# A change to a kernel

A Trainium2 kernel in Tile. Each change is traced through the code before it is run; then its result is given, and at the end why.

## The inputs

From the reference program:

~~~python
kernel_name = 'mk_conv_seq_d2_conv_nchw128_360a70'
~~~

The reference program's inputs, by name, type and shape:

~~~text
x: float32 [32, 128, 56, 56]
L0_conv_dw_kernel: float32 [128, 1, 7, 7]
L0_conv_dw_bias: float32 [128]
L0_conv_ln_gamma: float32 [128]
L0_conv_ln_beta: float32 [128]
L0_conv_Wg: float32 [128, 8]
L0_conv_bg: float32 [8]
L0_conv_W1: float32 [8, 128, 512]
L0_conv_b1: float32 [8, 512]
L0_conv_W2: float32 [8, 512, 128]
L0_conv_b2: float32 [8, 128]
L0_conv_layer_scale: float32 [128, 1, 1]
L1_conv_conv_w: float32 [64, 128, 3, 3]
L1_conv_bn1_g: float32 [64]
L1_conv_bn1_b: float32 [64]
L1_conv_bn1_m: float32 [64]
L1_conv_bn1_v: float32 [64]
L1_conv_cg1_w: float32 [4, 64, 1, 1]
L1_conv_cg1_b: float32 [4]
L1_conv_cgbn_g: float32 [4]
L1_conv_cgbn_b: float32 [4]
L1_conv_cgbn_m: float32 [4]
L1_conv_cgbn_v: float32 [4]
L1_conv_cg2_w: float32 [64, 4, 1, 1]
L1_conv_cg2_b: float32 [64]
L1_conv_tau: float32 [8, 1, 1]
~~~

## The kernel

This version passes the check below. Parts that the changes do not touch are left out, as marked.

~~~python
from contextlib import ExitStack
import concourse.bass as bass
import concourse.tile as tile
from concourse import mybir
from concourse._compat import with_exitstack
F32 = mybir.dt.float32
I32 = mybir.dt.int32
AF = mybir.ActivationFunctionType
ALU = mybir.AluOpType
AX = mybir.AxisListType
PSUM = bass.MemoryType.PSUM
DRAM = bass.MemoryType.DRAM
C = 128
H = W = 56
RP = 59
XL = 62 * RP + 6
NQ = H * RP
INT0 = 3 * RP + 3
NT = H // 2
E = 8
FF = 512
DD = 64
KF = 29
NPIX = H * W
P8 = 8
NB = H // P8
NP = NB * NB
NCB = NB + 1
PK = P8 * (P8 + 6)
CB = 8
BIG = 1.0e30
def interior(ap, h0, nh):
    at = INT0 + h0 * RP
    return ap[:, at : at + nh * RP].rearrange("p (h w) -> p h w", w=RP)[:, :, 0:W]
def rowbc(ap, n):
    return ap.rearrange("(o c) -> o c", o=1).broadcast_to([n, ap.shape[0]])
@with_exitstack
def conv_seq_kernel(ctx: ExitStack, tc: tile.TileContext, t: dict, out: bass.AP, dbg: dict):
    nc = tc.nc
    NI = t["xp"].shape[0]
    HI = NI // 2
    J = HI * NP
    cap = int(1.25 * (NI * NPIX) / E)
    NSLOT = E * cap
    assert NI % 4 == 0 and cap % 4 == 0
    const = ctx.enter_context(tc.tile_pool(name="const", bufs=1))
    route = ctx.enter_context(tc.tile_pool(name="route", bufs=1))
    route2 = ctx.enter_context(tc.tile_pool(name="route2", bufs=1))
    dram = ctx.enter_context(tc.tile_pool(name="dram", bufs=1, space=DRAM))
    banks = tc.tile_pool(name="psum", bufs=8, space=PSUM)
    psum = banks.__enter__()
    def bank(name):
        return psum.tile([128, 512], F32, tag="bank", name=name)
    def load(pool, name, shape, src, eng=None):
        s = pool.tile(shape, F32, name=name, tag=name)
        (eng or nc.sync).dma_start(out=s, in_=src)
        return s
    ident = load(const, "ident", [128, 128], t["ident"])
    ones = const.tile([128, 128], F32, name="ones")
    nc.vector.memset(ones, 1.0)
    eps6 = const.tile([128, 1], F32, name="eps6")
    nc.vector.memset(eps6, 1.0e-6)
    xf = dram.tile([J * 128, C], F32, name="xf")
    yf = dram.tile([NSLOT + 1, C], F32, name="yf")
    xfv = xf.rearrange("(j p) c -> p j c", p=128)
    gates = [route.tile([128, J], F32, name=f"gate{r}") for r in (1, 2)]
    rkey = tc.tile_pool(name="rkey", bufs=1)
    rk = rkey.__enter__()
    key = rk.tile([128, E, J], F32, name="key")
    firsts = [rk.tile([128, J], F32, name=f"first{r}") for r in (1, 2)]
    TG = 2 * NP
    with tc.tile_pool(name="a1", bufs=1) as a1, tc.tile_pool(name="a2", bufs=2) as a2, tc.tile_pool(
        name="a3", bufs=3
    ) as a3, tc.tile_pool(name="a4", bufs=4) as a4:
        dwbB = load(a1, "dwbB", [128, C], rowbc(t["dw_bias"], 128))
        gB = load(a1, "gB", [128, C], rowbc(t["ln_gamma"], 128))
        bB = load(a1, "bB", [128, C], rowbc(t["ln_beta"], 128))
        wg = load(a1, "wg", [C, 32], t["Wg"])
        bgB = load(a1, "bgB", [128, E], rowbc(t["bg"], 128))
        revi = load(a1, "revi", [128, E], rowbc(t["revi"], 128))
        def conv(g, c0, y):
            xt = a3.tile([PK, CB, 4 * NCB * NB], F32, name="xt")
            nc.sync.dma_start(out=xt, in_=t["x8"][g, c0 // CB])
            wt = a3.tile([PK, CB, 2, P8 * P8], F32, name="wt")
            nc.sync.dma_start(out=wt, in_=t["wt"][c0 // CB])
            xv = xt.rearrange("k c (h n q) -> k c h n q", h=2, n=2)
            for c4 in range(0, CB, 4):
                ps = bank("psa")
                for c in range(4):
                    for b in range(2):
                        for h in range(2):
                            nc.tensor.matmul(
                                ps[h * 64 : (h + 1) * 64, c * TG : (c + 1) * TG],
                                lhsT=wt[:, c4 + c, b, :],
                                rhs=xv[:, c4 + c, h, :, b * NB : b * NB + NP],
                                start=(b == 0),
                                stop=(b == 1),
                            )
                cs = slice(c0 + c4, c0 + c4 + 4)
                nc.vector.tensor_tensor(
                    out=y[:, :, cs],
                    in0=ps[:, : 4 * TG].rearrange("p (c t) -> p t c", c=4),
                    in1=dwbB[:, cs].unsqueeze(1).broadcast_to([128, TG, 4]),
                    op=ALU.add,
                )
        def block(g, y, lg, t0, n):
            yb = y[:, t0 : t0 + n, :]
            sd = a4.tile([128, n], F32, name="sd", tag="sd")
            nb = a4.tile([128, n], F32, name="nb", tag="nb")
            made = {}
            def stats():
                st = a2.tile([128, n, 6], F32, name="st", tag="st")
                for i in range(n):
                    nc.vector.bn_stats(out=st[:, i, :], in_=y[:, t0 + i, :])
                me, mo, qe, qo = (st[:, :, i] for i in (1, 4, 2, 5))
                df = a2.tile([128, n], F32, name="df", tag="df")
                nc.vector.tensor_tensor(out=df, in0=me, in1=mo, op=ALU.subtract)
                nc.vector.tensor_tensor(out=nb, in0=me, in1=mo, op=ALU.add)
                nc.vector.tensor_tensor(out=sd, in0=qe, in1=qo, op=ALU.add)
                nc.vector.scalar_tensor_tensor(
                    out=df, in0=df, scalar=C / 4.0, in1=df, op0=ALU.mult, op1=ALU.mult
                )
                nc.vector.tensor_tensor(out=sd, in0=sd, in1=df, op=ALU.add)
                nc.scalar.activation(sd, sd, AF.Sqrt, scale=1.0 / C, bias=eps6)
                nc.vector.reciprocal(sd, sd)
                nc.vector.scalar_tensor_tensor(
                    out=nb, in0=nb, scalar=-0.5, in1=sd, op0=ALU.mult, op1=ALU.mult
                )
            def norm():
                for i in range(n):
                    yi = y[:, t0 + i, :]
                    nc.scalar.activation(
                        yi, yi, AF.Identity, scale=sd[:, i : i + 1], bias=nb[:, i : i + 1]
                    )
                for w, op in ((gB, ALU.mult), (bB, ALU.add)):
                    nc.vector.tensor_tensor(
                        out=yb, in0=yb, in1=w.unsqueeze(1).broadcast_to([128, n, C]), op=op
                    )
                nc.scalar.dma_start(out=xfv[:, g * TG + t0 : g * TG + t0 + n, :], in_=yb)
            def across():
                made["yT"] = []
                for i0 in range(0, n, 4):
                    ni = min(4, n - i0)
                    pt = bank("pyt")
                    for i in range(ni):
                        nc.tensor.transpose(pt[:, i * 128 : (i + 1) * 128], y[:, t0 + i0 + i, :], ident)
                    yT = a4.tile([C, 512], F32, name="yT")
                    nc.scalar.copy(yT[:, : ni * 128], pt[:, : ni * 128])
                    made["yT"].append(yT)
            if n == 16:
                def logits():
                    pq = bank("plq")
                    for k in range(4):
                        nc.tensor.matmul(
                            pq[32 * k : 32 * (k + 1), :],
                            lhsT=wg,
                            rhs=made["yT"][k],
                            start=True,
                            stop=True,
                            tile_position=(0, 32 * k),
                        )
                    lq = made["lq"] = a2.tile([128, 512], F32, name="lq")
                    nc.scalar.copy(lq, pq)
                def back():
                    pl = bank("pl")
                    for i in range(4):
                        nc.tensor.transpose(
                            pl[:, i * 128 : (i + 1) * 128], made["lq"][:, i * 128 : (i + 1) * 128], ident
                        )
                    nc.vector.tensor_tensor(
                        out=lg[:, t0 : t0 + n, :].rearrange("p (k i) e -> p i k e", i=4),
                        in0=pl.rearrange("p (i k e) -> p i k e", i=4, k=4)[:, :, :, :E],
                        in1=bgB.unsqueeze(1).unsqueeze(1).broadcast_to([128, 4, 4, E]),
                        op=ALU.add,
                    )
            else:
                def logits():
                    pl = made["pl"] = bank("pl")
                    for i in range(n):
                        nc.tensor.matmul(
                            pl[:, i * E : (i + 1) * E],
                            lhsT=made["yT"][i // 4][:, i % 4 * 128 : (i % 4 + 1) * 128],
                            rhs=wg[:, :E],
                            start=True,
                            stop=True,
                        )
                def back():
                    nc.vector.tensor_tensor(
                        out=lg[:, t0 : t0 + n, :],
                        in0=made["pl"][:, : n * E].rearrange("p (t e) -> p t e", e=E),
                        in1=bgB.unsqueeze(1).broadcast_to([128, n, E]),
                        op=ALU.add,
                    )
            return [stats, norm, across, logits, back]
        def choose(g, lg):
            cut = slice(g * TG, (g + 1) * TG)
            bE = [128, TG, E]
            tops, hots = [], []
            cand = a1.tile(bE, F32, name="cand", tag="cand")
            for r in range(2):
                top = a2.tile([128, TG], F32, name=f"top{r}", tag=f"top{r}")
                first = firsts[r][:, cut]
                hot = a1.tile(bE, F32, name=f"hot{r}", tag=f"hot{r}")
                nc.vector.tensor_reduce(out=top, in_=lg, axis=AX.X, op=ALU.max)
                nc.vector.tensor_tensor(
                    out=cand, in0=lg, in1=top.unsqueeze(2).broadcast_to(bE), op=ALU.is_equal
                )
                nc.vector.tensor_tensor(
                    out=cand, in0=cand, in1=revi.unsqueeze(1).broadcast_to(bE), op=ALU.mult
                )
                nc.vector.tensor_reduce(out=first, in_=cand, axis=AX.X, op=ALU.max)
                nc.vector.tensor_tensor(
                    out=hot, in0=cand, in1=first.unsqueeze(2).broadcast_to(bE), op=ALU.is_equal
                )
                if r == 0:
                    nc.vector.scalar_tensor_tensor(
                        out=lg.rearrange("p t e -> p (t e)"),
                        in0=hot.rearrange("p t e -> p (t e)"),
                        scalar=-BIG,
                        in1=lg.rearrange("p t e -> p (t e)"),
                        op0=ALU.mult,
                        op1=ALU.add,
                    )
                tops.append(top)
                hots.append(hot)
            m1, e1 = tops
            w1, w2 = gates[0][:, cut], gates[1][:, cut]
            nc.vector.tensor_tensor(out=e1, in0=e1, in1=m1, op=ALU.subtract)
            nc.scalar.activation(e1, e1, AF.Exp)
            nc.vector.tensor_scalar(out=e1, in0=e1, scalar1=1.0, scalar2=None, op0=ALU.min)
            nc.vector.tensor_scalar(out=m1, in0=e1, scalar1=1.0, scalar2=None, op0=ALU.add)
            nc.vector.reciprocal(m1, m1)
            nc.vector.tensor_scalar(out=w1, in0=m1, scalar1=0.5, scalar2=1.0, op0=ALU.max, op1=ALU.min)
            nc.vector.tensor_tensor(out=w2, in0=e1, in1=w1, op=ALU.mult)
            hot = hots[0]
            nc.vector.tensor_tensor(out=hot, in0=hot, in1=hots[1], op=ALU.add)
            nc.vector.tensor_tensor(
                out=key[:, :, cut].rearrange("p e t -> p t e"),
                in0=hot,
                in1=w1.unsqueeze(2).broadcast_to(bE),
                op=ALU.mult,
            )
        NS = C // CB
        sizes = [16] * (TG // 16) + ([TG % 16] if TG % 16 else [])
        def plan(g, y):
            lg = a2.tile([128, TG, E], F32, name="lg")
            at = {}
            t0 = 0
            for b, n in enumerate(sizes):
                for i, phase in enumerate(block(g, y, lg, t0, n)):
                    at.setdefault(b * 3 // 2 + i, []).append(phase)
                t0 += n
            last = max(at)
            at[last + 1] = [lambda: choose(g, lg)]
            return at
        behind = {}
        for g in range(HI // 2):
            y = a2.tile([128, TG, C], F32, name="y")
            for k in range(NS):
                conv(g, k * CB, y)
# ... lines 261 to 270 left out
    psum_c = tc.tile_pool(name="psum_c", bufs=6, space=PSUM)
    psum = psum_c.__enter__()
    psum_r = tc.tile_pool(name="psum_r", bufs=2, space=PSUM)
    psumr = psum_r.__enter__()
    def rbank(name):
        return psumr.tile([128, 512], F32, tag="rbank", name=name)
    slot1 = route2.tile([128, J], I32, name="slot1")
    slot2 = route2.tile([128, J], I32, name="slot2")
    WV = 128 + J
    U = -(-WV // 128)
    NC = -(-cap // 128)
    I16 = mybir.dt.int16
    with tc.tile_pool(name="b1", bufs=1) as b1, tc.tile_pool(name="b2", bufs=2) as b2, tc.tile_pool(
        name="c1", bufs=1
    ) as c1, tc.tile_pool(name="c2", bufs=2) as c2, tc.tile_pool(name="c4", bufs=4) as c4:
# ... lines 286 to 292 left out
        W2 = c1.tile([C, E, FF // C, C], F32, name="W2")
        for e in range(E):
            nc.sync.dma_start(out=W2[:, e], in_=t["W2"][e].rearrange("(k p) c -> p k c", p=C))
        b1t = load(c1, "b1t", [C, E, FF // C], t["b1"].rearrange("(e k) p -> p e k", e=E))
        b2t = load(c1, "b2t", [128, E * C], rowbc(t["b2"].rearrange("e c -> (e c)"), 128))
        lsB = load(c1, "lsB", [C, C], rowbc(t["layer_scale"], C))
        nc.vector.tensor_tensor(
            out=W2.rearrange("p e k c -> p (e k) c"),
            in0=W2.rearrange("p e k c -> p (e k) c"),
            in1=lsB.unsqueeze(1).broadcast_to([C, E * FF // C, C]),
            op=ALU.mult,
        )
        b2v = b2t.rearrange("p (e c) -> p e c", e=E)
        nc.vector.tensor_tensor(out=b2v, in0=b2v, in1=lsB.unsqueeze(1).broadcast_to([128, E, C]), op=ALU.mult)
        zrow = c1.tile([1, C], F32, name="zrow")
        nc.vector.memset(zrow, 0.0)
        nc.sync.dma_start(out=yf[NSLOT : NSLOT + 1, :], in_=zrow)
        blocks = b1.tile([128, U, NC], F32, name="blocks")
        for u in range(U):
            nc.vector.tensor_scalar(
                out=blocks[:, u, :], in0=iota[:, :NC], scalar1=float(-u), scalar2=None, op0=ALU.add
            )
        token = b1.tile([128, WV], F32, name="token")
# ... lines 316 to 319 left out
        def count(op, thr, cnt, name):
            part = b2.tile([128, E], F32, name="part", tag="part")
            for e in range(E):
                junk = b2.tile([128, J], F32, name="junk", tag="junk")
# ... lines 324 to 332 left out
            pn = rbank(name)
            nc.tensor.matmul(pn[:, :E], lhsT=ones, rhs=part, start=True, stop=True)
            nc.vector.tensor_copy(cnt, pn[:, :E])
        thr = b1.tile([128, E], F32, name="thr")
        nc.vector.memset(thr, 0.5)
        for k in range(1, 25):
            step = 2.0 ** -k
            trial = b2.tile([128, E], F32, name="trial")
            cnt = b2.tile([128, E], F32, name="cnt")
            nc.vector.tensor_scalar(out=trial, in0=thr, scalar1=step, scalar2=None, op0=ALU.add)
            count(ALU.is_ge, trial, cnt, "pcnt")
            nc.vector.tensor_scalar(
                out=cnt, in0=cnt, scalar1=float(cap), scalar2=step, op0=ALU.is_ge, op1=ALU.mult
            )
            nc.vector.tensor_tensor(out=thr, in0=thr, in1=cnt, op=ALU.add)
        room = b1.tile([128, E], F32, name="room")
        count(ALU.is_gt, thr, room, "pgt")
        nc.vector.tensor_scalar(out=room, in0=room, scalar1=-1.0, scalar2=float(cap), op0=ALU.mult, op1=ALU.add)
        HJ = J // 2
        NQB = J // NB
        onesj = b1.tile([128, J], F32, name="onesj")
        nc.vector.memset(onesj, 1.0)
        s1f = b1.tile([128, J], F32, name="s1f")
        s2f = b1.tile([128, J], F32, name="s2f")
        nc.vector.memset(s1f, float(NSLOT))
        nc.vector.memset(s2f, float(NSLOT))
        def listing(e, ids):
            tie = b2.tile([128, J], F32, name="tie")
            keep = b2.tile([128, J], F32, name="keep")
            incl = b2.tile([128, J], F32, name="incl")
            rank = b2.tile([128, J], F32, name="rank")
            rows = b2.tile([128, NQB], F32, name="rows")
            base = b2.tile([128, NQB], F32, name="base")
            total = b2.tile([128, 1], F32, name="total")
            bank_ = {}
            steps = []
            def masks():
                nc.vector.tensor_scalar(
                    out=tie, in0=key[:, e, :], scalar1=thr[:, e : e + 1], scalar2=None, op0=ALU.is_equal
                )
                nc.vector.tensor_scalar(
                    out=keep, in0=key[:, e, :], scalar1=thr[:, e : e + 1], scalar2=None, op0=ALU.is_gt
                )
            steps.append(masks)
            def along(h):
                cut = slice(h * HJ, (h + 1) * HJ)
                bank_["t"], bank_["u"] = rbank("prt"), rbank("pru")
                nc.tensor.matmul(bank_["t"][:, :HJ], lhsT=m_row, rhs=tie[:, cut], start=True, stop=True)
                nc.tensor.matmul(bank_["u"][:, :HJ], lhsT=m_col, rhs=tie[:, cut], start=True, stop=True)
            def along2(h):
                cut = slice(h * HJ, (h + 1) * HJ)
                nc.vector.tensor_tensor_scan(
                    out=incl[:, cut],
                    data0=reset[:, cut],
                    data1=bank_["t"][:, :HJ],
                    initial=0.0,
# ... lines 389 to 391 left out
                nc.vector.tensor_tensor(
                    out=rank[:, cut], in0=bank_["u"][:, :HJ], in1=incl[:, cut], op=ALU.add
                )
            for h in range(2):
                steps.append(lambda h=h: along(h))
                steps.append(lambda h=h: along2(h))
            def sums():
                nc.vector.tensor_copy(rows, incl.rearrange("p (q c) -> p q c", c=NB)[:, :, NB - 1])
                nc.vector.tensor_reduce(out=total, in_=rows, axis=AX.X, op=ALU.add)
            def rowsums():
                pb = bank_["b"] = rbank("prb")
                nc.tensor.matmul(pb[:, :NQB], lhsT=m_block, rhs=rows, start=True, stop=True)
                nc.tensor.matmul(pb[:, 128 : 128 + NQB], lhsT=m_below, rhs=rows, start=True, stop=True)
                nc.tensor.matmul(pb[:, 256:257], lhsT=m_half, rhs=total, start=True, stop=True)
            def ranks():
                pb = bank_["b"]
                nc.vector.tensor_copy(total, pb[:, 256:257])
                nc.vector.tensor_tensor_scan(
                    out=base, data0=onesj[:, :NQB], data1=pb[:, :NQB], initial=total, op0=ALU.mult, op1=ALU.add
                )
                nc.vector.tensor_tensor(out=base, in0=pb[:, 128 : 128 + NQB], in1=base, op=ALU.add)
                rv = rank.rearrange("p (q c) -> p q c", c=NB)
                nc.vector.tensor_tensor(
                    out=rv, in0=rv, in1=base.unsqueeze(2).broadcast_to([128, NQB, NB]), op=ALU.add
                )
            def kept():
                nc.vector.scalar_tensor_tensor(
                    out=tie, in0=rank, scalar=room[:, e : e + 1], in1=tie, op0=ALU.is_lt, op1=ALU.mult
                )
                nc.vector.tensor_tensor(out=keep, in0=keep, in1=tie, op=ALU.add)
            def before():
                nc.vector.tensor_tensor_scan(
                    out=incl, data0=onesj, data1=keep, initial=0.0, op0=ALU.mult, op1=ALU.add
                )
            start = b2.tile([128, 4], F32, name="start")
            start_i = b2.tile([128, 1], I32, name="start_i")
            def starts():
                pb = bank_["s"] = rbank("pst")
                nc.tensor.matmul(pb[:, :1], lhsT=below, rhs=incl[:, J - 1 : J], start=True, stop=True)
            def starts2():
                pb = bank_["s"]
                nc.vector.tensor_scalar(
                    out=start[:, 0:1], in0=pb[:, :1], scalar1=float(e * cap - NSLOT), scalar2=None, op0=ALU.add
                )
                nc.vector.tensor_copy(start_i, pb[:, :1])
# ... lines 437 to 445 left out
            v = [b2.tile([128, WV], I16, name=f"v{i}") for i in range(2)]
            mv = b2.tile([128, WV], I16, name="mv")
            bit = b2.tile([128, WV], I16, name="bit")
            def shifts():
                nc.vector.memset(v[0][:, :128], 0.0)
                nc.vector.tensor_tensor(out=incl, in0=incl, in1=keep, op=ALU.subtract)
                nc.vector.tensor_tensor(out=rank, in0=iota[:, :J], in1=incl, op=ALU.subtract)
                nc.vector.scalar_tensor_tensor(
                    out=v[0][:, 128:], in0=rank, scalar=start[:, 2:3], in1=keep, op0=ALU.add, op1=ALU.mult
                )
            steps += [sums, rowsums, ranks, kept, before, starts, starts2, shifts]
            def move(k):
                a, b = v[k % 2], v[1 - k % 2]
                d = 1 << k
                nc.vector.tensor_single_scalar(bit, a, d, op=ALU.bitwise_and)
                nc.vector.tensor_scalar(out=bit, in0=bit, scalar1=0.0, scalar2=None, op0=ALU.is_gt)
                nc.vector.tensor_tensor(out=mv, in0=a, in1=bit, op=ALU.mult)
                nc.vector.tensor_tensor(out=b, in0=a, in1=mv, op=ALU.subtract)
                nc.vector.tensor_tensor(
                    out=b[:, : WV - d], in0=b[:, : WV - d], in1=mv[:, d:], op=ALU.add
                )
# ... lines 467 to 469 left out
            val = b2.tile([128, U * 128], F32, name="val")
            hot = b2.tile([128, U, NC], F32, name="hot")
            def values():
                a = v[nbit % 2]
                vl = val[:, :WV]
                nc.vector.scalar_tensor_tensor(
                    out=vl, in0=a, scalar=128.0, in1=token, op0=ALU.mult, op1=ALU.add
                )
                nc.vector.scalar_tensor_tensor(out=vl, in0=a, scalar=0.0, in1=vl, op0=ALU.is_gt, op1=ALU.mult)
                if WV < U * 128:
                    nc.vector.memset(val[:, WV:], 0.0)
                nc.vector.tensor_scalar(
                    out=hot, in0=blocks, scalar1=start[:, 3:4], scalar2=None, op0=ALU.is_equal
                )
            def collect():
                pi = bank_["i"] = rbank("pid")
                for u in range(U):
                    nc.tensor.matmul(
                        pi[:, :NC],
                        lhsT=val[:, u * 128 : (u + 1) * 128],
                        rhs=hot[:, u, :],
                        start=(u == 0),
                        stop=(u == U - 1),
                    )
            def done():
                nc.vector.tensor_copy(ids, bank_["i"][:, :NC])
            steps += [values, collect, done]
            def slots(r, s):
                if r == 0:
                    nc.vector.scalar_tensor_tensor(
                        out=incl, in0=incl, scalar=start[:, 0:1], in1=keep, op0=ALU.add, op1=ALU.mult
                    )
                nc.vector.scalar_tensor_tensor(
                    out=tie, in0=firsts[r], scalar=float(E - e), in1=incl, op0=ALU.is_equal, op1=ALU.mult
                )
                nc.vector.tensor_tensor(out=s, in0=s, in1=tie, op=ALU.add)
            late = [lambda: slots(0, s1f), lambda: slots(1, s2f)]
            return steps, late
        def fetch(e, ids, c0):
            ns = min(512, cap - c0 * 128)
            xg = c4.tile([128, 4, C], F32, name="xg")
            xT = c2.tile([C, 512], F32, name="xT")
            pt = bank("pxt")
            for q in range(-(-ns // 128)):
                n = min(128, ns - q * 128)
                nc.gpsimd.indirect_dma_start(
                    out=xg[:n, q, :],
                    out_offset=None,
                    in_=xf,
                    in_offset=bass.IndirectOffsetOnAxis(ap=ids[:n, c0 + q : c0 + q + 1], axis=0),
                )
                nc.tensor.transpose(pt[:, q * 128 : q * 128 + n], xg[:n, q, :], ident[:n, :n])
            nc.vector.tensor_copy(xT[:, :ns], pt[:, :ns])
            return ns, xT
        def spans(ns):
            full = ns // 128
            return ([(128, slice(0, full))] if full else []) + (
                [(ns % 128, slice(full, full + 1))] if ns % 128 else []
            )
        def expert(e, c0, ns, xT):
            hT = c2.tile([C, FF // C, 512], F32, name="hT")
            for f in range(FF // C):
                ph = bank("ph")
                nc.tensor.matmul(
                    ph[:, :ns], lhsT=W1[:, e, f * C : (f + 1) * C], rhs=xT[:, :ns], start=True, stop=True
                )
                nc.scalar.activation(hT[:, f, :ns], ph[:, :ns], AF.Gelu, bias=b1t[:, e, f : f + 1])
            py = bank("py")
            for q in range(-(-ns // 128)):
                n = min(128, ns - q * 128)
                for f in range(FF // C):
                    nc.tensor.matmul(
                        py[:n, q * C : (q + 1) * C],
                        lhsT=hT[:, f, q * 128 : q * 128 + n],
                        rhs=W2[:, e, f, :],
                        start=(f == 0),
                        stop=(f == FF // C - 1),
                    )
            yo = c4.tile([128, 4, C], F32, name="yo")
            row0 = e * cap + c0 * 128
            for n, q in spans(ns):
                nq = q.stop - q.start
                nc.vector.tensor_tensor(
                    out=yo[:n, q],
                    in0=py[:n, q.start * C : q.stop * C].rearrange("p (q c) -> p q c", c=C),
                    in1=b2v[:n, e : e + 1, :].broadcast_to([n, nq, C]),
                    op=ALU.add,
                )
                at = row0 + q.start * 128
                nc.sync.dma_start(
                    out=yf[at : at + nq * n, :].rearrange("(q p) c -> p q c", p=n), in_=yo[:n, q]
                )
        def idtile():
            return b2.tile([128, NC], I32, name="ids")
        ids = idtile()
        steps, late = listing(0, ids)
        for s in steps:
            s()
        chunks = list(range(0, NC, 4))
        now = fetch(0, ids, 0)
        for e in range(E):
            todo = late
            if e + 1 < E:
                ids2 = idtile()
                steps, late = listing(e + 1, ids2)
                todo = todo + steps
            per = -(-len(todo) // (len(chunks) - 1))
            for i, c0 in enumerate(chunks):
                if i + 1 < len(chunks):
                    then = fetch(e, ids, chunks[i + 1])
                elif e + 1 < E:
                    then = fetch(e + 1, ids2, 0)
                expert(e, c0, *now)
                now = then
                for s in todo[:per]:
                    s()
                todo = todo[per:]
            if e + 1 < E:
                ids = ids2
        nc.vector.tensor_copy(slot1, s1f)
        nc.vector.tensor_copy(slot2, s2f)
    psum_r.__exit__(None, None, None)
    psum_c.__exit__(None, None, None)
    rkey.__exit__(None, None, None)
    d1 = ctx.enter_context(tc.tile_pool(name="d1", bufs=1))
    d2 = ctx.enter_context(tc.tile_pool(name="d2", bufs=2))
    d4 = ctx.enter_context(tc.tile_pool(name="d4", bufs=4))
    psum = ctx.enter_context(tc.tile_pool(name="psum_d", bufs=7, space=PSUM))
    psum1 = ctx.enter_context(tc.tile_pool(name="psum_g", bufs=1, space=PSUM))
    eps5 = d1.tile([128, 1], F32, name="eps5")
    nc.vector.memset(eps5, 1.0e-5)
    def batchnorm(name, n):
        p = load(d1, name, [n, 5], t[name])
        scale = d1.tile([n, 1], F32, name=name + "_scale")
        shift = d1.tile([n, 1], F32, name=name + "_shift")
        nc.scalar.activation(scale, p[:, 0:1], AF.Sqrt, bias=eps5[:n])
        nc.vector.reciprocal(scale, scale)
        nc.vector.tensor_tensor(out=scale, in0=scale, in1=p[:, 1:2], op=ALU.mult)
        nc.vector.tensor_tensor(out=shift, in0=p[:, 4:5], in1=p[:, 3:4], op=ALU.subtract)
        nc.vector.tensor_tensor(out=shift, in0=shift, in1=scale, op=ALU.mult)
        nc.vector.tensor_tensor(out=shift, in0=shift, in1=p[:, 2:3], op=ALU.add)
        return scale, shift
    cw = load(d1, "cw", [C, 9, DD], t["conv_w"])
    bsc, bsh = batchnorm("bn1", 128)
    g1 = load(d1, "g1", [128, 8], t["cg1"])
    g2 = load(d1, "g2", [8, 128], t["cg2"])
    g2b = load(d1, "g2b", [128, 1], t["cg2_b"])
    gsc, gbi = batchnorm("cgbn", 8)
    tau = load(d1, "tau", [128, 1], t["tau"])
    neg = load(d1, "neg", [128, 128], t["neg"])
    meanw = load(d1, "meanw", [128, 128], t["meanw"])
    rw = load(d1, "rw", [2 * W, 4 * KF], t["rw"])
    rh = load(d1, "rh", [2 * H, 4 * KF], t["rh"])
    ih = load(d1, "ih", [4 * KF, 2 * H], t["ih"])
    iw = load(d1, "iw", [4 * KF, 2 * W], t["iw"])
    def layer1_input(pr):
        xps = []
        for i in range(2):
            xp = d4.tile([C, XL], F32, name="xp")
            nc.sync.dma_start(out=xp, in_=t["xp"][pr + i * HI])
            xps.append(xp)
        def step(rb):
            j0 = pr * NP + rb * NB
            xs = d2.tile([128, NB, C], F32, name="xs")
            nc.sync.dma_start(out=xs, in_=xfv[:, j0 : j0 + NB, :])
            for s, gate in zip((slot1, slot2), gates):
                y = d4.tile([128, NB, C], F32, name="y")
                for m in range(NB):
                    nc.gpsimd.indirect_dma_start(
                        out=y[:, m, :],
                        out_offset=None,
                        in_=yf,
                        in_offset=bass.IndirectOffsetOnAxis(ap=s[:, j0 + m : j0 + m + 1], axis=0),
                    )
                nc.vector.tensor_tensor(
                    out=y,
                    in0=y,
                    in1=gate[:, j0 : j0 + NB].unsqueeze(2).broadcast_to([128, NB, C]),
                    op=ALU.mult,
                )
                nc.vector.tensor_tensor(out=xs, in0=xs, in1=y, op=ALU.add)
            for m0 in range(0, NB, 4):
                nm = min(4, NB - m0)
                pt = bank("pxs")
                for m in range(nm):
                    nc.tensor.transpose(pt[:, m * 128 : (m + 1) * 128], xs[:, m0 + m, :], ident)
                pv = pt[:, : nm * 128].rearrange("p (m i r s) -> p i r m s", m=nm, i=2, r=P8)
                for i in range(2):
                    px = interior(xps[i], rb * P8, P8)[:, :, m0 * P8 : (m0 + nm) * P8]
                    px = px.rearrange("p r (m s) -> p r m s", m=nm)
                    nc.vector.tensor_tensor(out=px, in0=px, in1=pv[:, i], op=ALU.add)
        return xps, [lambda rb=rb: step(rb) for rb in range(NB)]
    following = layer1_input(0)
    def ahead():
        if following[1]:
            following[1].pop(0)()
    while following[1]:
        ahead()
    def across(src, n, to, copy):
        for i0 in range(0, n, 4):
            ni = min(4, n - i0)
            pt = bank("pt")
            for i in range(ni):
                s = src(i0 + i)
                m = to.shape[0]
                nc.tensor.transpose(pt[:m, i * 128 : (i + 1) * 128], s, ident)
            copy(
                to[:, i0 : i0 + ni, :].rearrange("p i c -> p (i c)"),
                pt[: to.shape[0], : ni * 128],
            )
            yield i0
    def along(frm, i0, n, by, to, copy):
        ni = min(4, n - i0)
        M = by.shape[1]
        pm = bank("pm")
        for i in range(ni):
            nc.tensor.matmul(
                pm[:, i * M : (i + 1) * M], lhsT=frm[:, i0 + i, :], rhs=by, start=True, stop=True
            )
        copy(to(i0, ni), pm[:, : ni * M])
    def transform(src, n, mid, by, to, copy1, copy2):
        last = None
        for i0 in across(src, n, mid, copy1):
            if last is not None:
                along(mid, last, n, by, to, copy2)
            last = i0
        along(mid, last, n, by, to, copy2)
    dve, act = nc.vector.tensor_copy, nc.scalar.copy
    K2 = 2 * KF
    for pr in range(NI // 2):
        xps = following[0]
        following = layer1_input(pr + 1) if pr + 1 < NI // 2 else ([], [])
        feat = d1.tile([128, NPIX], F32, name="feat")
        F0 = d2.tile([2 * W, NT, 128], F32, name="F0", tag="mid")
        T1 = d1.tile([128, H * K2], F32, name="T1", tag="chan")
        pg = psum1.tile([128, 128], F32, name="pg")
        rows = across(lambda j: feat[:, j * 2 * W : (j + 1) * 2 * W], NT, F0, dve)
        def behind(j0):
            along(F0, j0, NT, rw, lambda j, n: T1[:, 2 * j * K2 : 2 * (j + n) * K2], act)
            for j in range(j0, j0 + 4):
                nc.tensor.matmul(
                    pg, lhsT=F0[:, j, :], rhs=F0[:, j, :], start=(j == 0), stop=(j == NT - 1)
                )
        for g in range(NT // 4 + 2):
            if g < NT // 4:
                h0 = 8 * g
                pf = bank("pf")
                for k in range(9):
                    o = ((k // 3) * 3 + h0) * RP + (k % 3) * 3
                    for i in range(2):
                        nc.tensor.matmul(
                            pf[i * DD : (i + 1) * DD, : 8 * W],
                            lhsT=cw[:, k, :],
# ... lines 723 to 735 left out
        T2 = d2.tile([2 * H, KF, 128], F32, name="T2", tag="mid")
        Q = d1.tile([128, K2, K2], F32, name="Q")
# ... lines 738 to 748 left out
        nrm = d2.tile([128, 1], F32, name="nrm")
        gb = d2.tile([128, 128], F32, name="gb")
        nc.vector.scalar_tensor_tensor(
            out=gb, in0=pg, scalar=1.0, in1=ident, op0=ALU.mult, op1=ALU.mult, accum_out=nrm
        )
        nc.scalar.activation(nrm, nrm, AF.Sqrt, scale=float(NPIX), bias=eps6)
        nc.vector.reciprocal(nrm, nrm)
        nc.vector.tensor_scalar(
            out=gb, in0=pg, scalar1=nrm, scalar2=float(NPIX), op0=ALU.mult, op1=ALU.mult
        )
        pgt = bank("pgt")
        nc.tensor.transpose(pgt[:, :128], gb, ident)
        at_ = d2.tile([128, 128], F32, name="at_")
        nc.vector.tensor_scalar(out=at_, in0=pgt[:, :128], scalar1=nrm, scalar2=tau, op0=ALU.mult, op1=ALU.mult)
        nc.vector.tensor_tensor(out=at_, in0=at_, in1=neg, op=ALU.add)
        mx = d2.tile([128, 1], F32, name="mx")
        nc.vector.tensor_reduce(out=mx, in_=at_, axis=AX.X, op=ALU.max, negate=True)
        zs = d2.tile([128, 1], F32, name="zs")
        nc.scalar.activation(at_, at_, AF.Exp, bias=mx, accum_out=zs)
        nc.vector.reciprocal(zs, zs)
        nc.vector.tensor_scalar(out=at_, in0=at_, scalar1=zs, scalar2=None, op0=ALU.mult)
        pat = bank("pat")
        nc.tensor.transpose(pat[:, :128], at_, ident)
        attn = d2.tile([128, 128], F32, name="attn")
        nc.vector.tensor_copy(attn, pat[:, :128])
        def attend(g):
            pre = bank("pre")
            pim = bank("pim")
            ftf = feat[:, 8 * g * W : 8 * (g + 1) * W]
            nc.tensor.matmul(pre[:, : 8 * W], lhsT=attn, rhs=ftf, start=True, stop=True)
            nc.tensor.matmul(pim[:, : 8 * W], lhsT=meanw, rhs=ftf, start=True, stop=True)
            sr = d2.tile([128, 8 * W], F32, name="sr")
            si = d2.tile([128, 8 * W], F32, name="si")
# ... lines 782 to 784 left out
            for i in range(2):
                oa = d2.tile([DD, 8, W], F32, name="oa")
# ... lines 787 to 789 left out
                nc.vector.tensor_tensor(out=oa, in0=oa, in1=interior(xps[i], 8 * g, 8)[:DD], op=ALU.add)
                nc.sync.dma_start(out=out[pr + i * HI, :DD, 8 * g : 8 * g + 8, :], in_=oa)
        cc, cs = Q[:, :KF, :KF], Q[:, :KF, KF:]
        scq, ssq = Q[:, KF:, :KF], Q[:, KF:, KF:]
        X = d1.tile([128, 2, KF, KF], F32, name="X")
        Y = d1.tile([128, 2, KF, KF], F32, name="Y")
# ... lines 796 to 801 left out
        NF = 2 * KF * KF
        rest = list(range(NT // 4))
        for f0 in range(0, NF, 421):
            f1 = min(NF, f0 + 421)
            attend(rest.pop(0))
            pq = bank("pq")
            nc.tensor.matmul(pq[:8, : f1 - f0], lhsT=g1, rhs=Xf[:, f0:f1], start=True, stop=True)
            c1_ = d2.tile([8, 421], F32, name="c1_")
            nc.scalar.activation(c1_[:, : f1 - f0], pq[:8, : f1 - f0], AF.Gelu, scale=gsc, bias=gbi)
            pq2 = bank("pq2")
            nc.tensor.matmul(pq2[:, : f1 - f0], lhsT=g2, rhs=c1_[:, : f1 - f0], start=True, stop=True)
            gt = d2.tile([128, 421], F32, name="gt")
            nc.scalar.activation(gt[:, : f1 - f0], pq2[:, : f1 - f0], AF.Sigmoid, bias=g2b)
# ... lines 815 to 825 left out
        T3 = d2.tile([4 * KF, KF, 128], F32, name="T3", tag="mid")
        T4 = d1.tile([128, K2 * H], F32, name="T4", tag="chan")
# ... lines 828 to 832 left out
        T5 = d2.tile([4 * KF, NT, 128], F32, name="T5", tag="mid")
        def absolute(j0, pm):
            for i in range(2):
                ob = d2.tile([128, 2, 4, W], F32, name="ob")
                nc.scalar.activation(
                    ob[DD:],
                    pm[i * DD : (i + 1) * DD].rearrange("p (j b w) -> p b j w", b=2, w=W),
                    AF.Abs,
                )
                px = xps[i][DD:, INT0 : INT0 + H * RP].rearrange("p (b j w) -> p b j w", b=2, w=RP)
                nc.vector.tensor_tensor(out=ob[DD:], in0=ob[DD:], in1=px[:, :, j0 : j0 + 4, :W], op=ALU.add)
                po = out[pr + i * HI, DD:].rearrange("c (b j) w -> c b j w", b=2)
                nc.sync.dma_start(out=po[:, :, j0 : j0 + 4, :], in_=ob[DD:])
        def finish(j0):
            pm = bank("pm")
            for j in range(4):
                nc.tensor.matmul(
                    pm[:, j * 2 * W : (j + 1) * 2 * W], lhsT=T5[:, j0 + j, :], rhs=iw, start=True, stop=True
                )
            absolute(j0, pm[:, : 8 * W])
        last = None
        for j0 in across(lambda j: T4[:, bass.DynSlice(j, 4 * KF, step=NT)], NT, T5, dve):
            if last is not None:
                finish(last)
                if j0 == 16:
                    ahead()
            last = j0
        finish(last)
        while following[1]:
            ahead()
def constants(np):
# ... lines 864 to 869 left out
    R = np.concatenate([cos, sin], 1)
    alpha = np.tile(np.where((k == 0) | (k == KF - 1), 1.0, 2.0), 2)
# ... lines 872 to 894 left out
    return {
        "ident": np.eye(128, dtype=f),
        "below": (p[:, None] < p[None, :]).astype(f),
        "order": order,
# ... lines 899 to 902 left out
        "eye2": np.tile(np.eye(DD), (2, 1)).astype(f),
# ... lines 904 to 908 left out
def layouts(np, v):
# ... lines 910 to 917 left out
    big[:, :, 3 : 3 + H, 3 : 3 + W] = x
    x8 = np.zeros((n // 4, C // CB, P8, P8 + 6, CB, 2, 2, NCB, NB), f)
    for w in range(P8 + 6):
        cols = big[:, :, :, w : w + W : P8].reshape(2, n // 4, 2, C // CB, CB, NCB, P8, NB)
        x8[:, :, :, w] = cols.transpose(1, 3, 6, 4, 0, 2, 5, 7)
    taps = L0["dw_kernel"].reshape(C // CB, CB, 7, 7)
# ... lines 924 to 938 left out
    def bn(v, g, b, m, bias):
        return np.tile(np.stack([v, g, b, m, bias], 1), (2, 1))
    return {
        "xp": xp,
        "x8": x8.reshape(n // 4, C // CB, PK, CB, 4 * NCB * NB),
        "wt": wt.reshape(C // CB, PK, CB, 2, P8 * P8),
        "iota": np.arange(128 + n // 2 * NP, dtype=f),
        "reset": np.tile((np.arange(NB) > 0).astype(f), n // 2 * NB),
# ... lines 947 to 961 left out
        "cg2_b": np.tile(L1["cg2_b"], 2)[:, None],
        "tau": np.tile(np.repeat(L1["tau"].reshape(8), 8), 2)[:, None],
    }
def kernel(**inputs):
# ... lines 966 to 972 left out
    for name, a in {**layouts(_np, inputs), **constants(_np)}.items():
        a = _np.ascontiguousarray(a)
        arrays[f"in_{name}_dram"] = a
        t[name] = nc.dram_tensor(
# ... lines 977 to 979 left out
    out = nc.dram_tensor("out_0_dram", shape, F32, kind="ExternalOutput").ap()
    with _tile.TileContext(nc) as tc:
        conv_seq_kernel(tc, t, out, {})
    r = _run(nc, [arrays], core_ids=[0])
    return r.results[0]["out_0_dram"]
~~~

## The check

Each version is built for the chip and then run in the instruction-level simulator with its race detector on. The run must end, and the outputs must be finite and agree with the reference within bounds. A version can fail by a data race, a semaphore race, a deadlock, NaN or inf, wrong values, a read of memory that it has not written, or a refusal by the build. The simulator fills memory that was never written with NaN and refuses most reads of bytes that still belong to an earlier tile. Tile gives a tile its slot at its first write; tiles of one tag take their slots in the order in which the code first writes them, while other ready work may be reordered; a deadlock over slots is found when the kernel is built.

## Change 1, to the kernel above

~~~diff
--- before.py
+++ after.py
@@ -28,6 +28,8 @@
 NCB = NB + 1
 PK = P8 * (P8 + 6)
 CB = 8
+ROW = C + 4
+PITCH = 144
 BIG = 1.0e30
 def interior(ap, h0, nh):
     at = INT0 + h0 * RP
@@ -60,10 +62,9 @@
     nc.vector.memset(ones, 1.0)
     eps6 = const.tile([128, 1], F32, name="eps6")
     nc.vector.memset(eps6, 1.0e-6)
-    xf = dram.tile([J * 128, C], F32, name="xf")
+    xf = dram.tile([J * 128, PITCH], F32, name="xf")
     yf = dram.tile([NSLOT + 1, C], F32, name="yf")
     xfv = xf.rearrange("(j p) c -> p j c", p=128)
-    gates = [route.tile([128, J], F32, name=f"gate{r}") for r in (1, 2)]
     rkey = tc.tile_pool(name="rkey", bufs=1)
     rk = rkey.__enter__()
     key = rk.tile([128, E, J], F32, name="key")
@@ -136,7 +137,7 @@
                     nc.vector.tensor_tensor(
                         out=yb, in0=yb, in1=w.unsqueeze(1).broadcast_to([128, n, C]), op=op
                     )
-                nc.scalar.dma_start(out=xfv[:, g * TG + t0 : g * TG + t0 + n, :], in_=yb)
+                nc.scalar.dma_start(out=xfv[:, g * TG + t0 : g * TG + t0 + n, :C], in_=yb)
             def across():
                 made["yT"] = []
                 for i0 in range(0, n, 4):
@@ -224,20 +225,25 @@
                 tops.append(top)
                 hots.append(hot)
             m1, e1 = tops
-            w1, w2 = gates[0][:, cut], gates[1][:, cut]
+            meta = a2.tile([128, TG, 4], F32, name="meta")
+            w1, w2 = meta[:, :, 0], meta[:, :, 1]
             nc.vector.tensor_tensor(out=e1, in0=e1, in1=m1, op=ALU.subtract)
             nc.scalar.activation(e1, e1, AF.Exp)
             nc.vector.tensor_scalar(out=e1, in0=e1, scalar1=1.0, scalar2=None, op0=ALU.min)
             nc.vector.tensor_scalar(out=m1, in0=e1, scalar1=1.0, scalar2=None, op0=ALU.add)
             nc.vector.reciprocal(m1, m1)
-            nc.vector.tensor_scalar(out=w1, in0=m1, scalar1=0.5, scalar2=1.0, op0=ALU.max, op1=ALU.min)
-            nc.vector.tensor_tensor(out=w2, in0=e1, in1=w1, op=ALU.mult)
+            nc.vector.tensor_scalar(out=m1, in0=m1, scalar1=0.5, scalar2=1.0, op0=ALU.max, op1=ALU.min)
+            nc.vector.tensor_copy(w1, m1)
+            nc.vector.tensor_tensor(out=w2, in0=e1, in1=m1, op=ALU.mult)
+            nc.vector.tensor_copy(meta[:, :, 2], firsts[0][:, cut])
+            nc.vector.memset(meta[:, :, 3], 0.0)
+            nc.scalar.dma_start(out=xfv[:, cut, C:ROW], in_=meta)
             hot = hots[0]
             nc.vector.tensor_tensor(out=hot, in0=hot, in1=hots[1], op=ALU.add)
             nc.vector.tensor_tensor(
                 out=key[:, :, cut].rearrange("p e t -> p t e"),
                 in0=hot,
-                in1=w1.unsqueeze(2).broadcast_to(bE),
+                in1=m1.unsqueeze(2).broadcast_to(bE),
                 op=ALU.mult,
             )
         NS = C // CB
@@ -507,8 +513,9 @@
             return steps, late
         def fetch(e, ids, c0):
             ns = min(512, cap - c0 * 128)
-            xg = c4.tile([128, 4, C], F32, name="xg")
+            xg = c4.tile([128, 4, PITCH], F32, name="xg")
             xT = c2.tile([C, 512], F32, name="xT")
+            gates = []
             pt = bank("pxt")
             for q in range(-(-ns // 128)):
                 n = min(128, ns - q * 128)
@@ -518,15 +525,28 @@
                     in_=xf,
                     in_offset=bass.IndirectOffsetOnAxis(ap=ids[:n, c0 + q : c0 + q + 1], axis=0),
                 )
-                nc.tensor.transpose(pt[:, q * 128 : q * 128 + n], xg[:n, q, :], ident[:n, :n])
+                nc.tensor.transpose(pt[:, q * 128 : q * 128 + n], xg[:n, q, :C], ident[:n, :n])
+            gate = c4.tile([128, 4], F32, name="gate")
+            gat2 = c4.tile([128, 4], F32, name="gat2")
+            for n, q in spans(ns):
+                for to, i, op in ((gate, 0, ALU.is_equal), (gat2, 1, ALU.not_equal)):
+                    nc.vector.scalar_tensor_tensor(
+                        out=to[:n, q],
+                        in0=xg[:n, q, C + 2],
+                        scalar=float(E - e),
+                        in1=xg[:n, q, C + i],
+                        op0=op,
+                        op1=ALU.mult,
+                    )
+                nc.vector.tensor_tensor(out=gate[:n, q], in0=gate[:n, q], in1=gat2[:n, q], op=ALU.add)
             nc.vector.tensor_copy(xT[:, :ns], pt[:, :ns])
-            return ns, xT
+            return ns, xT, gate
         def spans(ns):
             full = ns // 128
             return ([(128, slice(0, full))] if full else []) + (
                 [(ns % 128, slice(full, full + 1))] if ns % 128 else []
             )
-        def expert(e, c0, ns, xT):
+        def expert(e, c0, ns, xT, gate):
             hT = c2.tile([C, FF // C, 512], F32, name="hT")
             for f in range(FF // C):
                 ph = bank("ph")
@@ -554,6 +574,12 @@
                     in0=py[:n, q.start * C : q.stop * C].rearrange("p (q c) -> p q c", c=C),
                     in1=b2v[:n, e : e + 1, :].broadcast_to([n, nq, C]),
                     op=ALU.add,
+                )
+                nc.vector.tensor_tensor(
+                    out=yo[:n, q],
+                    in0=yo[:n, q],
+                    in1=gate[:n, q].unsqueeze(2).broadcast_to([n, nq, C]),
+                    op=ALU.mult,
                 )
                 at = row0 + q.start * 128
                 nc.sync.dma_start(
@@ -631,8 +657,8 @@
         def step(rb):
             j0 = pr * NP + rb * NB
             xs = d2.tile([128, NB, C], F32, name="xs")
-            nc.sync.dma_start(out=xs, in_=xfv[:, j0 : j0 + NB, :])
-            for s, gate in zip((slot1, slot2), gates):
+            nc.sync.dma_start(out=xs, in_=xfv[:, j0 : j0 + NB, :C])
+            for s in (slot1, slot2):
                 y = d4.tile([128, NB, C], F32, name="y")
                 for m in range(NB):
                     nc.gpsimd.indirect_dma_start(
@@ -641,12 +667,6 @@
                         in_=yf,
                         in_offset=bass.IndirectOffsetOnAxis(ap=s[:, j0 + m : j0 + m + 1], axis=0),
                     )
-                nc.vector.tensor_tensor(
-                    out=y,
-                    in0=y,
-                    in1=gate[:, j0 : j0 + NB].unsqueeze(2).broadcast_to([128, NB, C]),
-                    op=ALU.mult,
-                )
                 nc.vector.tensor_tensor(out=xs, in0=xs, in1=y, op=ALU.add)
             for m0 in range(0, NB, 4):
                 nm = min(4, NB - m0)
~~~

### Trace

1. The hunks in order.
   - Constants: `ROW = C + 4` = 132 and `PITCH = 144`.
   - `xf` becomes [J*128, 144]. The two `gates` tiles in `route` go.
   - `norm` stores columns 0 to 127 only.
   - `choose` gains a `meta` tile [128, 98, 4] in `a2`, writes its four columns, stores it to `xfv[:, cut, C:ROW]`, and builds `key` from `m1`.
   - `fetch` makes `xg` [128, 4, 144], transposes columns 0 to 127, and builds `gate` and `gat2` in `c4`.
   - `expert` multiplies `yo` by `gate`.
   - `step` reads `:C` and loses its gate multiply.
   - No PSUM bank, tag of a bank or hand-written semaphore changes.

2. Space. `meta` takes 98*4*4 = 1568 bytes per slot, two slots, 3136 bytes. The `gates` release 2*J*4 bytes. Each `xg` slot grows from 2048 to 2304 bytes, 1024 over four slots. The gate tiles are 16 bytes each before padding. Growth is small. No total is formed here.

3. Numerics of `choose`. `m1` starts as `tops[0]` and `e1` as `tops[1]`. After the subtract, Exp and min, `e1` is at most 1. `m1` becomes 1/(1+e1), clamped to 0.5..1. Before the change the clamp wrote `w1` and `w2` used `w1`. Now the clamp writes `m1` in place, `nc.vector.tensor_copy(w1, m1)` stores it, and `w2` is `e1*m1`. These are the same numbers. `key` uses `m1`, which nothing alters between, so the threshold search is unchanged.

4. Is `firsts[0][:, cut]` ready when copied to `meta[:, :, 2]`? The loop over `r` writes `first` by `tensor_reduce` for r = 0 before `meta` is touched. Column 3 is set by `nc.vector.memset(meta[:, :, 3], 0.0)`. All four `meta` columns are therefore written before the DMA. Closed.

5. Is the `meta` store legal and ordered? Both sides are [128, 98, 4], in 16-byte runs. There are 128*98 = 12544 data runs, 784 per engine over 16 engines, far below the Trainium skill's DMA page limit of 65,535. `norm` writes bytes 0..511 of a row and `meta` bytes 512..527. The row pitch is 576 = 9*64 bytes, so the two stores name disjoint bytes. The gather reads tile `xf` after both, and Tile tracks DRAM tiles by access, so it waits for both stores. `meta` has two slots, and its reuse waits for the earlier store. No race appears.

6. Which bytes of `xf` have a writer? The prints show `xfv[..., :C]`, columns 0..127, and `xfv[:, cut, C:ROW]`, columns 128..131. Lines 261 to 270 are not seen. The printed `plan` reaches `xf` only through `norm` and `choose`. For g = 0, `cut` is 0..97; for g = 1 it is 98..195; the last g ends at J. The rows are all covered, but columns 132..143 of every row, 48 bytes, have no printed writer.

7. Which bytes are read? `step` reads `xfv[:, j0 : j0 + NB, :C]`, all written. `fetch` keeps `out=xg[:n, q, :]` with `in_=xf`. For q = 0, n = 128, the destination is [128, 144], so each index brings in a full 576-byte row. Does that include the unwritten tail? The source is the whole tile, not `xf[:, :ROW]`, and the destination is 144 wide. Columns 132..143 are therefore read from DRAM for every row of every gather, starting with `fetch(0, ids, 0)`. The check names a read of memory that was not written as a failure, and never-written memory holds NaN.

8. Do those columns go further? The transpose reads `xg[:n, q, :C]`. The gates read `C + 2`, `C` and `C + 1`, that is columns 130, 128 and 129. No arithmetic reads 132..143. Any NaN stays in `xg` and cannot reach an output. The fault is thus the DMA read itself, and its being caught depends on whether the simulator inspects gather sources in DRAM. `meta[:, :, 3]`, which nothing uses either, is zeroed before its DMA, while the tail of `xf` is not.

9. Gate selection. `slots` tests `firsts[r]` against `float(E - e)`, so column 130 equal to E - e means first choice. `gate` is (first == E-e)*w1 and `gat2` is (first != E-e)*w2, and their sum is the right weight. A padding slot has some finite weight, but no token's slot names it. Each in0 and in1 is an SBUF slice [n, nq] starting at partition 0, with step 144 along the free dimension. Both inputs start in one quadrant, so the VectorE two-input hang does not arise.

10. Partial chunks. `spans(ns)` gives the full groups as (128, 0..full), then (ns % 128, full..full+1). The gathers wrote exactly those rows and groups, `gate` is written there, and `expert` uses the same spans. `spans` is defined before the first call of `fetch`. Nothing unwritten is read in `gate`.

11. Slots of `c4`. Code order is fetch(next), expert(current), so two `gate` tiles are live among four slots. `yo` is multiplied in place before `yf` is stored. No waiting cycle appears.

12. The removed multiply. Before, a `yf` row was weighted after its gather; now it is weighted before the store. A dropped token still reads row NSLOT, filled from `zrow`, and adds zero. `layer_scale` is folded into W2 and b2, so the weighting commutes with it. Values agree.

13. Ranking. Values, space and ordering close. The one certain departure is in `fetch`: `in_=xf` is read over 144 columns of which only 132 are written, on every schedule, at the first gather. Against that stands step 8: the data are never used, so a simulator that lets a DMA carry unwritten DRAM bytes would pass the version. By the stated check the forecast is a read of unwritten memory, with real doubt left.

Verdict before the run: it reads memory that it has not written, or goes out of bounds (chance of passing: 40 in 100).

### Result

The version produced NaN or inf.

~~~text
NonfiniteError: xf_75 has 1536 nan elements, 8.333333333333332% of the runs that the gather moves
~~~

## Trying a fix

Step 7 found this. For one 128-row gather, 1536 is 128 * 12 unwritten elements of `xf_75`, and 12/144 is the 8.33%: columns 132 to 143. Those columns need a writer; widening `meta` supplies it and keeps whole-row indexing at the 144-column pitch.

~~~diff
--- before.py
+++ after.py
@@ -29,5 +29,4 @@
 PK = P8 * (P8 + 6)
 CB = 8
-ROW = C + 4
 PITCH = 144
 BIG = 1.0e30
@@ -226,5 +225,5 @@
                 hots.append(hot)
             m1, e1 = tops
-            meta = a2.tile([128, TG, 4], F32, name="meta")
+            meta = a2.tile([128, TG, PITCH - C], F32, name="meta")
             w1, w2 = meta[:, :, 0], meta[:, :, 1]
             nc.vector.tensor_tensor(out=e1, in0=e1, in1=m1, op=ALU.subtract)
@@ -237,6 +236,6 @@
             nc.vector.tensor_tensor(out=w2, in0=e1, in1=m1, op=ALU.mult)
             nc.vector.tensor_copy(meta[:, :, 2], firsts[0][:, cut])
-            nc.vector.memset(meta[:, :, 3], 0.0)
-            nc.scalar.dma_start(out=xfv[:, cut, C:ROW], in_=meta)
+            nc.vector.memset(meta[:, :, 3:], 0.0)
+            nc.scalar.dma_start(out=xfv[:, cut, C:], in_=meta)
             hot = hots[0]
             nc.vector.tensor_tensor(out=hot, in0=hot, in1=hots[1], op=ALU.add)
~~~

Each `meta` row now has 16 columns: three values and 13 zeros. With `norm`, the stores cover all 144 columns, so the gather finds no NaN. The store keeps 784 data runs per engine, now 64 bytes each. Two `meta` slots take 12544 bytes instead of 3136, 9408 more, in a phase dominated by 100352 bytes of `y`. That space, and a fault in the gate code hidden until now, are the remaining risks; passing is likely. Chance of passing: 88 in 100.

The patched version was refused by the build.

~~~text
ValueError: Not enough space for pool "a4" with 8.5 kb per partition, max_allocated=0 in MemoryType.SB. There was 3.3125 kb per partition left
  Pool allocated at kernel.py:74
  line 1001, in kernel: conv_seq_kernel(tc, t, out, {})
~~~

### A second try, on top of the first

The first try's cause stands, for the run with change 1 showed it, but the patch fell short on space: the build stopped before the gather, so the patch's effect on the NaN is still untested. `a4` asks for 8.5 kb, 8704 bytes, and 3.3125 kb, 3392 bytes, were left, so 5312 are missing. Widening `meta` from 4 to 16 columns added 9408 bytes over its two slots in `a2`; change 1 alone had 4096 to spare. A repair that keeps all 16 columns must free at least 5312 bytes. Taking `meta` from `a1`, which has one slot per tag, frees 98*16*4 = 6272. A separate 12-column pad of 4704 bytes beside the old `meta` would still be too large. `choose` runs once per `g`, and one slot only makes the next call wait for the previous store.

~~~diff
--- before.py
+++ after.py
@@ -225,5 +225,5 @@
                 hots.append(hot)
             m1, e1 = tops
-            meta = a2.tile([128, TG, PITCH - C], F32, name="meta")
+            meta = a1.tile([128, TG, PITCH - C], F32, name="meta")
             w1, w2 = meta[:, :, 0], meta[:, :, 1]
             nc.vector.tensor_tensor(out=e1, in0=e1, in1=m1, op=ALU.subtract)
~~~

The pools gain 6272 bytes where 5312 were missing, so `a4` fits with 960 over. Later pools are as in change 1, which was built. The single `meta` slot cannot deadlock: the store that releases it depends on its own writes and not on the next `meta`. All 144 columns of `xf` stay written, so the gather should be finite. What remains is a fault in the gate multiply that neither run reached or judged. Chance of passing: 91 in 100.

The patched version passed the check.

The run confirms that every gathered column of `xf` now has a writer and that the pools fit. It also clears the gate multiply, within the bounds of the check; the patched version was not run on a chip. The patch cures the fault and keeps all of the change. It gives up the second slot of `meta`: the next `choose` writes `meta` after the previous store has read it. No other place needs mending.

## Why change 1 failed

The rule comes from the message: data that a gather moves must be finite, whether or not they are used later. In the kernel before the change `xf` had only `C` columns, all stored by `norm`, and that protected the same whole-row gather. The first try met a second rule: pools open together must fit in one partition's space, and each slot of a widened tile counts.

On a chip (not run) the printed code shows no harm: the transpose reads `:C`, the gates read `C`, `C + 1` and `C + 2`, so the tail is moved and never computed on. Only the checker objects.

The trace in hindsight. The forecast of a failure and its cause were right, but the verdict and step 13 name the kind as a read of unwritten memory, while the run reports NaN or inf. Steps 6 and 7 decided it and hold. Step 6 noted that lines 261 to 270 are left out; the runs bear out its reading.

The result settles the doubt of step 8, whether the simulator "inspects gather sources in DRAM": it does, and it reports them as NaN elements. That step's finding that such NaN "cannot reach an output" did not save the version. Step 2 formed no total; the build of the first try shows how little room was left beside the pools that hold `meta`, which the patched version respects with a single slot.

To carry over. When a DRAM row is padded to a wider pitch, compare the columns that all stores cover with the columns that a whole-row gather moves; unwritten padding fails this check even if nothing computes on it.
